# A change to a kernel

A Trainium2 kernel in Tile. Each change is traced through the code before it is run; then its result is given, and at the end why.

## The inputs

From the reference program:

~~~python
kernel_name = 'mk_cond_seq_d1_seqx_r2_8b4419'
_drawn_inputs = setup_inputs
def setup_inputs(seed: int=0):
    np.random.seed(seed)
    _w = jnp.asarray
    def _rec_inputs():
        import jax
        import jax.numpy as jnp
        _rk = jax.random.key(seed)
        x = -0.0003929 + 0.9999 * jax.random.normal(jax.random.fold_in(_rk, 1), (4, 1024, 512), jnp.float32)
        _lenS = 1024 - jax.random.randint(jax.random.fold_in(_rk, 7), (4,), 0, max(1, 1024 // 4) + 1, jnp.int32)
        _lenS2 = 1024 - jax.random.randint(jax.random.fold_in(_rk, 8), (4,), 0, max(1, 1024 // 4) + 1, jnp.int32)
        cond_256 = -0.0209273 + 1.04763 * jax.random.normal(jax.random.fold_in(_rk, 11), (4, 128), jnp.float32)
        return (x, cond_256)
    x, cond_256 = _rec_inputs()
    def _L0_cond_setup():
        import jax, jax.numpy as jnp
        import numpy as np
        EPS = 1e-06
        def act_quant(x):
            scale = 127.0 / jnp.clip(jnp.max(jnp.abs(x), axis=-1, keepdims=True), 1e-05, None)
            return jnp.clip(jnp.round(x * scale), -128.0, 127.0) / scale
        def weight_quant(w):
            scale = 1.0 / jnp.clip(jnp.mean(jnp.abs(w)), 1e-05, None)
            return jnp.clip(jnp.round(w * scale), -1.0, 1.0) / scale
        key = jax.random.key(seed)
        k0, k1, k2, k3, k4 = jax.random.split(key, 5)
        B, S, D, FF, C = (4, 2048, 512, 2048, 128)
        return {'x': jax.random.normal(k0, (B, S, D), jnp.float32), 'cond': jax.random.normal(k1, (B, C), jnp.float32), 'norm_w': jax.random.normal(k2, (D, C), jnp.float32) * 0.02, 'up_w': jax.random.normal(k3, (2 * FF, D), jnp.float32) * 0.02, 'down_w': jax.random.normal(k4, (D, FF), jnp.float32) * 0.02}
    _L0_cond_all = _L0_cond_setup()
    _L0_cond_in = {k: v for k, v in _L0_cond_all.items() if k in ('norm_w', 'up_w', 'down_w')}
    del _L0_cond_all
    return {'x': x, 'cond_256': cond_256, 'L0_cond_norm_w': _L0_cond_in['norm_w'], 'L0_cond_up_w': _L0_cond_in['up_w'], 'L0_cond_down_w': _L0_cond_in['down_w']}
def setup_inputs(seed=0):
    import zlib
    import numpy as np
    out = dict(_drawn_inputs(seed))
    spreads = {}
    factors = {}
    for name, (base, spread) in spreads.items():
        noise = np.random.default_rng([zlib.crc32(name.encode()), seed]).standard_normal(out[name].shape)
        drawn = base * np.exp(spread * noise) if base else spread * noise
        out[name] = jnp.asarray(drawn.astype(out[name].dtype))
    for name, factor in factors.items():
        out[name] = (out[name] * factor).astype(out[name].dtype)
    return out
~~~

## The kernel

This version passes the check below. Parts that the changes do not touch are left out, as marked.

~~~python
from contextlib import ExitStack
from itertools import islice, zip_longest
import concourse.bass as bass
import concourse.tile as tile
from concourse import bass_isa, mybir
from concourse.masks import make_identity
from concourse._compat import with_exitstack
F32 = mybir.dt.float32
F16 = mybir.dt.float16
BF16 = mybir.dt.bfloat16
F8 = mybir.dt.float8e4
I32 = mybir.dt.int32
# ... lines 13 to 39 left out
):
    nc = tc.nc
    PE, ACT, DVE, POOL, SP = nc.tensor, nc.scalar, nc.vector, nc.gpsimd, nc.sync
    B, S, D = x.shape
    C = cond.shape[1]
    FF = down_w.shape[1]
    TOK = 512
# ... lines 47 to 49 left out
    NJ = FF // P
    xf = x.flatten_outer_dims()
    of = out.flatten_outer_dims()
    xv = xf.rearrange("(b h a r) d -> b a r h d", b=B, h=2, a=NA)
    cpool = ctx.enter_context(tc.tile_pool(name="const", bufs=1))
    sm = ctx.enter_context(tc.tile_pool(name="small", bufs=2))
    wpool = ctx.enter_context(tc.tile_pool(name="work", bufs=2))
# ... lines 57 to 82 left out
    for n in (1, 2, 4, 8, 16):
        DVE.tensor_scalar(col[:, n : 2 * n], col[:, :n], float(n), None, ALU.add)
# ... lines 85 to 128 left out
    def bank(tag, bufs, shape=None, name=None):
# ... lines 130 to 165 left out
    def cond_largest(b0, b1):
        v = scT[:, :, b0:b1]
        if b0 == 0:
            DVE.tensor_scalar(v, v, 1.0, None, ALU.add)
# ... lines 170 to 174 left out
    def cond_over(mx, b0, b1, tag):
        pm = bank(tag, {"po": 3}.get(tag, 2), [B, P], f"pm_{b0}")[: b1 - b0]
# ... lines 177 to 195 left out
    def cond_spread(dg, b0, b1, tag):
        n = b1 - b0
        pd = bank(tag, {"po": 3}.get(tag, 2), [P, B], f"pd_{b0}")[:, :n]
# ... lines 199 to 231 left out
    def wn(j):
        if j in W_HERE:
            return R[:, 1, W_HERE[j] : W_HERE[j] + 2 * D].rearrange("p (t d) -> p t d", t=2)
        return H[:, W_EARLY.get(j, W_SLOT[j % 3])]
# ... lines 236 to 243 left out
    def row_place(j):
        return H[:, ROW_SLOT.get(j, 15 + j % 2)]
    def w_largest(j, t0=0, t1=2):
        t = slice(t0, t1)
        am = sm.tile([P, 2], F32, name=f"wam_{j}_{t0}", tag="wam")[:, t]
        if j >= BY_SUM:
            for n in range(2):
                jk = row_place(j).bitcast(F16)[:, n, :D]
                ACT.activation(
                    jk, wn(j)[:, n], AF.Abs, scale=0.5 / W_UP, accum_out=am[:, n : n + 1]
                )
            return am
        DVE.tensor_reduce(am, wn(j)[:, t], AX.X, ALU.max, apply_absolute_value=True)
        return am
    def w_factor_steps(j, am, t0=0, t1=2):
        t = slice(t0, t1)
        if j >= BY_SUM:
            DVE.tensor_tensor(w_pow[:, :, 0].bitcast(I32), am.bitcast(I32), emask, ALU.bitwise_and)
            yield
            DVE.tensor_reduce(sw[:, j], w_pow, AX.X, ALU.max)
        else:
            pow2_floor(am)
            yield
            DVE.scalar_tensor_tensor(sw[:, j, t], am, 2.0**-100, undo_up[:, t], ALU.max, ALU.mult)
# ... lines 268 to 274 left out
    def w_factor(j, am, t0=0, t1=2):
        in_turn(w_factor_steps(j, am, t0, t1))
    def w_range(j, t0=0, t1=2):
        w_factor(j, w_largest(j, t0, t1), t0, t1)
    def w_gain(j):
        if j < 3:
            DVE.tensor_tensor(sg0[:, j, :], sw[:, j, :], dx[:, 0:1].to_broadcast([P, 2]), ALU.mult)
        elif j % 2 == 0 or j == NJ - 1:
            c = slice(j - 1, j + 1)
            ACT.activation(sg0[:, c], sw[:, c], AF.Copy, scale=dx[:, 0:1])
    ROWS = 2
    LATE = 6
    def w_scale(j, ts=(1, 0), eng=None):
        eng = eng or (ACT if j >= ROWS else POOL)
        for t in ts:
            w, r = wn(j)[:, t], iv[j][:, t : t + 1]
            if eng is ACT:
                ACT.activation(w, w, AF.Copy, scale=r)
# ... lines 293 to 338 left out
    def s_sum(j, n, eng=POOL):
        v = wn(j).rearrange("p t (n f) -> p t n f", n=2)
        a11, a12, a21, a22 = v[:, 1, 0], v[:, 1, 1], v[:, 0, 0], v[:, 0, 1]
        o, m, l, op = (
            (0, a21, a22, ALU.add), (2, a11, a21, ALU.subtract),
# ... lines 344 to 360 left out
    def s_low(j, n, eng=POOL):
# ... lines 362 to 421 left out
        jk = wpool.tile([P, HF], BF16, name=f"djk_{n}", tag="gm" if n >= D_HERE else "sc", bufs=1)
        ACT.activation(jk, d_part(n), AF.Abs, accum_out=wsum[:, n : n + 1])
    def d_total():
        DVE.tensor_reduce(wmean, wsum, AX.X, ALU.add)
        POOL.partition_all_reduce(wmean, wmean, P, bass_isa.ReduceOp.add)
# ... lines 427 to 438 left out
    def d_round(n):
        ACT.activation(dn[n], dn[n], AF.Copy, scale=wsc, bias=MAGIC)
# ... lines 441 to 456 left out
    def rsqrt(ssq, rs, eng=POOL):
        eng.tensor_scalar(ssq, ssq, 1.0 / D, EPS, ALU.mult, ALU.add)
        POOL.tensor_tensor(rs, ssq, neghalf[:, : rs.shape[-1]], ALU.pow)
    class Tokens:
        def __init__(self, b, a, at=None, nx_at=None):
            self.b, self.a = b, a
            if at is None:
                if b == 1 and a % 2:
                    v = wpool.tile([P, 2 * TOK], F32, name=f"xa_{b}_{a}", tag="am", bufs=1)
# ... lines 466 to 469 left out
            else:
                v = h_slots(at, 2)
# ... lines 472 to 492 left out
        def scale(self, sc, h):
# ... lines 494 to 496 left out
            else:
                ACT.activation(xn, xn, AF.Copy, scale=r)
                POOL.tensor_tensor(xn, xn, sc, ALU.mult)
        def sum(self, n, eng=POOL):
            xn, xt = self.xn, self.xt
            b11, b21 = xn[:, 0, :HALF], xn[:, 0, HALF:]
            b12, b22 = xn[:, 1, :HALF], xn[:, 1, HALF:]
            o, m, l, op = (
                (3, b22, b12, ALU.subtract), (1, b12, b11, ALU.subtract),
                (2, xt[:, 3], b11, ALU.add), (0, b21, xt[:, 2], ALU.subtract),
            )[n]
            eng.tensor_tensor(xt[:, o], m, l, op)
        def scale_and_sum(self, sc):
            for h in range(2):
                self.scale(sc, h)
            for n in range(4):
                self.sum(n)
# ... lines 514 to 557 left out
    def product(c, g, ps, start, stop, n0=0, n1=6):
# ... lines 559 to 561 left out
        for n, (w, l, k) in list(enumerate(TERMS))[n0:n1]:
# ... lines 563 to 567 left out
    def plain(j, t, h, ps):
# ... lines 569 to 574 left out
        for n, (w, l, k) in enumerate(terms):
# ... lines 576 to 580 left out
    def t0_whole(m, k0, h, eng=DVE):
        v = XP[:, :, k0 : k0 + 2, h * TOK : (h + 1) * TOK]
        eng.tensor_tensor(TMP[m], v[:, 0], v[:, 1], ALU.add)
# ... lines 584 to 607 left out
    def half_gelu(j, h):
        t1 = wpool.tile([P, TOK], F32, name=f"g_{j}_{h}", tag="t1")
        ACT.activation(t1, halves[j, h][0], AF.Gelu, scale=gain(j, 1))
        halves[j, h].append(t1)
    def half_value(j, h):
        tag = ("po", 3) if j == WHOLE and not h else ("E", 2)
        halves[j, h].append(bank(*tag, name=f"pv_{j}_{h}"))
# ... lines 615 to 618 left out
    def plain_first(between):
# ... lines 620 to 625 left out
        for n, (t, w, l, k) in enumerate(order):
# ... lines 627 to 635 left out
        ACT.activation(t1, ps[1], AF.Gelu, scale=gain(0, 1))
        DVE.scalar_tensor_tensor(h_half(0, 0), ps[0], gain(0, 0), t1, ALU.mult, ALU.mult)
    live = {}
    class Slot:
# ... lines 640 to 642 left out
        def first(self):
            if self.g == LAST * NJ + TWO.stop:
# ... lines 645 to 666 left out
        def second_gelu(self):
            self.t1 = wpool.tile([P, TOK], F32, name=f"t1_{self.g}", tag="t1")
            ACT.activation(self.t1, self.B, AF.Gelu, scale=gain(self.g, 1))
# ... lines 670 to 677 left out
        def gate_sum(self):
            DVE.tensor_tensor(self.t2, self.E, self.t2, ALU.add)
        def gate_gelu(self):
            ACT.activation(self.t2, self.t2, AF.Gelu, scale=gain(self.g, 1))
        def value(self):
            product(6, self.g, self.A, False, True)
        def value_sum(self):
            DVE.tensor_tensor(self.v, self.A, self.v, ALU.add)
# ... lines 686 to 690 left out
    LAST = B - 1
# ... lines 692 to 711 left out
    def two_load(c, m):
        r, n = two_raw(c, m), PLACE[c]
        for i in range(2):
            j = block(LAST * NJ + 2 * m + i)
# ... lines 716 to 720 left out
    def two_tokens(c, eng):
        f, o = two["f"], two["T", c]
        t = t_view(LAST)[:, :, c]
        v = [t[:, :, n].rearrange("p a k t -> p k a t") for n in range(2)]
        b11, b12, b21, b22 = (f[:, n] for n in range(4))
        def whole():
            w = f.rearrange("p (k h) t -> p k (h t)", k=2).rearrange("p k (a t) -> p k a t", t=P)
            eng.tensor_tensor(w, v[0], v[1], ALU.add)
        def sums():
            eng.tensor_tensor(b22, b22, b12, ALU.subtract)
            eng.tensor_tensor(b12, b12, b11, ALU.subtract)
            eng.tensor_tensor(b11, b22, b11, ALU.add)
            eng.tensor_tensor(b21, b21, b11, ALU.subtract)
# ... lines 734 to 737 left out
        return whole, sums, high, low
    def two_weights(c, m):
# ... lines 740 to 743 left out
        w = g.rearrange("p (j k) f -> p j (k f)", j=2)
        def sums():
            POOL.tensor_tensor(w, r[:, :, 0], r[:, :, 1], ALU.add)
            POOL.tensor_tensor(a11, a11, a21, ALU.subtract)
            POOL.tensor_tensor(a21, a21, a22, ALU.add)
            POOL.tensor_tensor(a22, a22, a11, ALU.subtract)
            POOL.tensor_tensor(a12, a12, a22, ALU.subtract)
        def split():
            ACT.copy(o[:, :, 0], g)
            POOL.tensor_tensor(o[:, :, 1], g, o[:, :, 0], ALU.subtract)
        return sums, split
    class Inner:
        def __init__(self, c, m, Z, out, uv):
            self.c, self.m, self.Z, self.out = c, m, Z, out
            self.u, self.v = uv[:, 0], uv[:, 1]
        def weight(self, name, w):
            if name in IN_W:
                return two["W", self.c][:, IN_W.index(name), w]
            r = two_raw(self.c, self.m)[:, int(name[1]) - 1, w]
            return r.rearrange("p (k f) -> p k f", k=2)[:, int(name[2]) - 1]
        def tokens(self, name, l):
            if name in IN_T:
                v = two["T", self.c][:, IN_T.index(name), l]
                return v.rearrange("p (a t) -> p a t", t=P)
            h, k = int(name[2]) - 1, int(name[1]) - 1
            return t_view(LAST)[:, 2 * h : 2 * h + 2, self.c, l, k, :]
        def product(self, a, b, bank, half, start=False):
            o = bank[:, half * HALF : (half + 1) * HALF].rearrange("p (a t) -> p a t", t=P)
            for n, (w, l) in enumerate(((1, 0), (0, 1), (0, 0))):
                PE.matmul(
                    o, self.weight(a, w), self.tokens(b, l), start=start and n == 0, stop=n == 2,
                    skip_group_check=True,
                )
        def first(self):
            self.product("A11", "B11", self.Z, 1, True)
            self.product("S3", "T3", self.Z, 0, True)
        def first_copy(self):
            m1 = self.Z[:, HALF:].rearrange("p (y o) -> p y o", y=1).to_broadcast([P, 2, HALF])
            ACT.copy(self.out.rearrange("p (y o) -> p y o", y=2), m1)
            ACT.copy(self.v, self.Z[:, :HALF])
        def second(self):
            self.product("A22", "T4", self.Z, 0)
            self.product("S2", "T2", self.out, 1)
            self.product("A12", "B21", self.out, 0)
        def second_copy(self):
            ACT.copy(self.u, self.out[:, HALF:])
        def third(self):
            self.product("S1", "T1", self.out, 1)
        def lower_left(self, o):
            DVE.tensor_tensor(o[:, :HALF], self.Z[:, :HALF], self.u, ALU.add)
        def lower_right(self, o):
# ... lines 795 to 801 stand in the diff
        live[g + 1] = o
        run, ran = even, odd
        more = m + 1 < TWO.stop // 2
        w0 = two_weights(0, m + 1) if more else (nothing,) * 2
        w4 = two_weights(4, m + 1) if more else (nothing,) * 2
        e.A = po_bank(f"A_{g}")
        z4 = po_bank(f"Z4_{g}")
        z0 = po_bank(f"Z0_{g}")
        e.E = bank("E", 2, name=f"E_{g}")
        o.A = bank("A", 2, name=f"A_{g + 1}")
        o.v = wpool.tile([P, TOK], F32, name=f"v_{g + 1}", tag="v")
        uv = wpool.tile([P, 2, HALF], F32, name=f"uv_{g}", tag="t1")
        p0 = Inner(0, m, z0, e.A, uv)
        p4 = Inner(4, m, z4, e.E, two["uv", 4])
        p0.first()
        p4.first()
        p0.first_copy()
        p4.first_copy()
        prev.gate()
        prev.gate_sum()
        run("x")
        p0.second()
        p4.second()
        w0[0]()
        p0.second_copy()
        p4.second_copy()
        if more:
            two_load(4, m + 1)
        p0.third()
        p0.lower_left(o.A)
        p0.lower_right(o.A)
        prev.third(0, 3)
        p4.third()
        p4.lower_left(o.v)
        p4.lower_right(o.v)
        prev.gate_gelu()
        p0.fourth()
        prev.third(3, 6)
        e.first_copy()
        w0[1]()
        p4.fourth()
        w4[0]()
        prev.value_out()
        prev.third_out()
        run("y")
        e.fifth()
        e.fifth_copy()
        e.v = two["v"]
        ACT.copy(e.v, e.E)
        e.second()
        e.second_gelu()
        run("z")
        e.value()
        e.value_sum()
        o.first_copy()
        if m + 2 < TWO.stop // 2:
            two_load(0, m + 2)
        even("loads")
        e.gate()
        e.gate_sum()
        ran("x")
        o.fifth()
        o.fifth_copy()
        o.E = bank("E", 2, name=f"E_{g + 1}")
        ACT.copy(o.E, o.v)
        e.gate_gelu()
        e.value_out()
        w4[1]()
# ... lines 870 to 876 stand in the diff
        o.value_sum()
        ran("z")
        odd("loads")
    def slot(
        g, x=nothing, y=nothing, z=nothing, early=nothing, mid=(nothing,) * 3, late=nothing
    ):
        up = g < B * NJ
        prev = live.pop(g - 1, None)
        if up:
            cur = live[g] = Slot(g)
            cur.first()
            cur.first_copy()
            early()
            cur.fourth()
            cur.fourth_copy()
            cur.second()
            cur.second_gelu()
        prev.third()
        prev.third_out()
        x()
        if up:
            cur.fifth()
            cur.fifth_copy()
        mid[0]()
        y()
        prev.gate()
        prev.gate_sum()
        mid[1]()
        prev.gate_gelu()
        if up:
            cur.value()
            cur.value_sum()
        mid[2]()
        prev.value_out()
        late()
        z()
    def pair_max(b, i, h):
        v = h_slots(b * NJ + 2 * i, 2)[:, :, h].rearrange("p j t -> p t j")
        m = m_view(b, h)
        if i == 0:
            return [lambda: DVE.tensor_reduce(m, v, AX.X, ALU.max, apply_absolute_value=True)]
        gm = []
        def largest():
            gm.append(wpool.tile([P, TOK], F32, name=f"gm_{b}_{i}_{h}", tag="gm", bufs=1))
            DVE.tensor_reduce(gm[0], v, AX.X, ALU.max, apply_absolute_value=True)
        return [largest, lambda: DVE.tensor_tensor(m, m, gm[0], ALU.max)]
    ready = sm.tile([P, 1], F32, name="ready", bufs=1)
    DVE.memset(ready, 0.0)
    def get_ready():
        POOL.partition_all_reduce(ready, ready, P, bass_isa.ReduceOp.max)
    def am_tile(b):
        return wpool.tile([P, 2 * TOK], F32, name=f"am_{b}", tag="am", bufs=1)
    def token_max(b, h, am):
        c = slice(h * TOK, (h + 1) * TOK)
        POOL.partition_all_reduce(am[:, c], m_view(b, h), P, bass_isa.ReduceOp.max)
    def token_scale(h, am):
        c = slice(h * TOK, (h + 1) * TOK)
        yield 0.5, lambda: DVE.tensor_scalar(
            am[:, c], am[:, c], 1e-5, 1.0 / 127.0, ALU.max, ALU.mult
        )
        def part(n):
            c = slice(n * P, (n + 1) * P)
            return lambda: DVE.reciprocal(am[:, c], am[:, c])
# ... lines 940 to 942 left out
    def token_row(h, am):
        few = sm.tile([P, TOK // FOLD], F32, name=f"few_{h}", tag="few")[:FOLD]
        v = am[0:1, h * TOK : (h + 1) * TOK]
# ... lines 946 to 948 left out
        row = wpool.tile([P, TOK], F32, name=f"row_{h}", tag="gm", bufs=1)[0:1]
# ... lines 950 to 953 left out
    def token_spread(b, h, row, am):
        c = slice(h * TOK, (h + 1) * TOK)
        POOL.partition_broadcast(am[:, c], row, P)
        SP.dma_start(out=am_dram[b : b + 1, c], in_=row)
    def token_turn(b, am, h0=0, h1=2):
        c = slice(h0 * TOK, h1 * TOK)
        SP.dma_start(out=am_dram[b : b + 1, c], in_=am[0:1, c])
# ... lines 961 to 968 left out
    def grid_of(b, i, h):
        g = b * NJ + 2 * i
        lo, hi = sorted((block(g), block(g + 1)))
# ... lines 972 to 974 left out
    def quant_scale(b, i, h, s, eng=DVE):
        v, _ = grid_of(b, i, h)
        r = s[:, h * TOK : (h + 1) * TOK].rearrange("p (o t) -> p o t", o=1)
        eng.tensor_tensor(v, v, r.to_broadcast([P, 2, TOK]), ALU.mult)
    def quant_round(b, i, h):
        v, q = grid_of(b, i, h)
        DVE.tensor_scalar(q, by_tile(v), MAGIC, MAGIC, ALU.add, ALU.subtract)
    def quant_up(b, i, h):
        v, _ = grid_of(b, i, h)
        ACT.activation(v, v, AF.Copy, bias=MAGIC)
    def quant_down(b, i, h):
        v, q = grid_of(b, i, h)
        ACT.activation(q, by_tile(v), AF.Copy, bias=-MAGIC)
# ... lines 988 to 1005 left out
    def down_end(b, h, a, po, xr, dq, c=slice(None), eng=SP):
        n = h * NA + a
        DVE.scalar_tensor_tensor(xr, po, dq[:, n : n + 1], xr, ALU.mult, ALU.add)
        eng.dma_start(out=of[rows_of(b, h, a), c], in_=xr)
    class Pair:
# ... lines 1011 to 1017 left out
        def sum1(self, place):
            self.s[1] = place.bitcast(BF16)
            DVE.tensor_tensor(self.s[1], self.part(1, 0), self.part(1, 1), ALU.add)
        def sums(self, place2=None, place4=None):
            a11, a12, a21 = self.part(0, 0), self.part(0, 1), self.part(1, 0)
            self.s[2] = place2.bitcast(F16) if place2 is not None else self.part(0, 0, F16)
            self.s[4] = place4.bitcast(F16) if place4 is not None else self.part(0, 1, F16)
            DVE.tensor_tensor(a21, a11, a21, ALU.subtract)
            DVE.tensor_tensor(self.s[2], self.s[1], a11, ALU.subtract)
            DVE.tensor_tensor(self.s[4], a12, self.s[2], ALU.subtract)
            self.s[3] = a21
# ... lines 1029 to 1045 left out
        def third(self, xrs, dq, now=True):
# ... lines 1047 to 1051 left out
            self.apart = not now
            if now:
# ... lines 1054 to 1071 left out
        def onto(self, h, v, c):
            n = h * NA + self.a
            xr = self.xrs[h][:, c]
            DVE.scalar_tensor_tensor(xr, v, self.dq[:, n : n + 1], xr, ALU.mult, ALU.add)
# ... lines 1076 to 1096 left out
    def rsqrt_root(n, m):
        z = sm.tile([P, m], F32, name=f"newton_{n}", bufs=1)
        ACT.activation(z, ssq0[:, n : n + m], AF.Sqrt, scale=1.0 / D, bias=eps)
        return z
    def rsqrt_steps(n, m, z):
# ... lines 1102 to 1105 left out
        DVE.tensor_scalar(ms, t, 1.0 / D, EPS, ALU.mult, ALU.add)
# ... lines 1107 to 1111 left out
        DVE.scalar_tensor_tensor(y, z, 1.5, y, ALU.add, ALU.mult)
    def first_scale(n, eng):
        r = rs0[:, n : n + 1]
        if eng is ACT:
            ACT.activation(X0[:, n], X0[:, n], AF.Copy, scale=r)
# ... lines 1117 to 1122 left out
    def first_high(h, k, pt):
        c = slice(h * TOK, (h + 1) * TOK)
        ACT.activation(XP[:, 0, k, c], pt, AF.Copy, scale=scT[:, k, 0:1])
# ... lines 1126 to 1165 left out
    am = w_largest(0, 1, 2)
    root = rsqrt_root(2, 2)
    factor = w_factor_steps(0, am, 1, 2)
# ... lines 1169 to 1239 left out
    def keep(name, f):
        def go(*at):
            made[name] = f(*at)
        return go
    def range_of(j):
        ams[j] = w_largest(j)
    def lm(i, h, n):
        if n == 0:
            made["m", i, h] = pair_max(0, i, h)
# ... lines 1249 to 1251 left out
    T0_SUMS = [
        lambda: t0_sum(3, 3, 1, ALU.subtract), lambda: t0_sum(1, 1, 0, ALU.subtract),
        lambda: t0_sum(0, 3, 0, ALU.add), lambda: t0_sum(2, 2, 0, ALU.subtract),
# ... lines 1255 to 1258 left out
    BOTH = (POOL, DVE)
    STEPS = {
# ... lines 1261 to 1282 left out
        "t_root": lambda a: toks[a].root(), "t_scale": lambda a, h: toks[a].scale(made["sc"], h),
        "t_sum": lambda a, n, e=0: toks[a].sum(n, BOTH[e]), "t_high": lambda a, n: toks[a].high(n),
        "t_low": lambda a, n: toks[a].low(DVE, n), "t_turn": lambda a, n: toks[a].turn(n),
        "max": lm, "o_whole": lambda m, k, h: t0_whole(m, k, h, POOL),
# ... lines 1287 to 1297 left out
    def take(steps):
        for step in steps.split():
            name, *at = step.split(".")
            STEPS[name](*map(int, at))
# ... lines 1302 to 1342 left out
        slot.9.6 w_gain.12 t_high.1.1 slot.9.7 slot.8.5 w_scale.12.0 slot.8.10 slot.9.11 slot.9.8 s_spill.10.0
        slot.9.12 rows_low.11 slot.9.9 max.3.0.1 slot.8.13 s_sum.11.0 s_sum.11.2 s_high.11.0 s_low.11.0.1
        t_low.1.1 s_sum.11.3 s_high.11.1 slot.8.14 slot.10.0 slot.10.1 s_turn.10.0 w_scale.12.1 t_high.1.0
        slot.10.2 max.2.1.0 slot.8.11 rows_high.12 s_spill.10.2 slot.8.8 s_turn.10.1 slot.8.12 slot.10.4
        slot.10.6 s_spill.8.1 slot.8.9 s_turn.11.0 slot.10.5 slot.9.15 s_sum.12.0 t_sum.1.3 s_sum.12.2.1
        slot.10.3 t_sum.1.1 t_high.1.2 s_low.11.1 s_spill.9.1 s_high.12.0 max.2.1.1 t_square.2.1 rows_low.12
        t_low.1.0 t_low.1.2 slot.10.13 slot.10.14 s_spill.11.0 max.3.1.0 slot.10.10 rows_turn.11 s_low.12.0
        t_square.2.0 s_sum.12.3 t_root.2 slot.11.0 s_sum.12.1.1 slot.10.7 slot.11.1 slot.8.15 slot.10.8
        s_spill.11.2 slot.10.9 slot.11.6 s_high.12.1 w_range.13 slot.11.4 s_low.12.1 max.3.1.1 w_factor.13
        s_turn.11.1 slot.11.5 slot.11.2 slot.10.11 w_scale.13.1 rows_turn.12 slot.12.0 w_range.14 w_scale.13.0
        slot.11.3 t_scale.2.0 s_spill.11.1 slot.11.7 s_sum.13.0 s_turn.12.0 s_sum.13.2 rows_high.13 slot.11.13
        slot.11.10 t_scale.2.1 t_sum.2.1 t_sum.2.0.1 w_factor.14 w_load.15 w_gain.14 s_spill.10.1 s_sum.13.3
        s_spill.12.2 w_scale.14.0 slot.11.14 slot.12.1 slot.10.12 rows_low.13 slot.11.11 slot.11.12 slot.10.15
        slot.12.2 slot.12.4 s_turn.12.1 t_turn.1.1 t_turn.1.0 s_sum.13.1.1 slot.12.6 t_sum.2.2 rows_turn.13
        s_high.13.0 slot.12.5 slot.11.8 t_sum.2.3.1 w_scale.14.1 slot.11.15 slot.12.7 slot.12.13 rows_high.14
        s_spill.12.0 slot.11.9 slot.12.3 s_low.13.0 s_turn.13.0 s_sum.14.0.1 slot.13.0 w_range.15 w_factor.15
        gains s_high.13.1 w_scale.15.0 s_low.13.1 slot.12.14 slot.12.10 max.4.0.0 s_sum.14.1.1 slot.13.1
        s_sum.14.2 s_high.14.0 s_sum.14.3 slot.13.2 slot.13.3 max.4.0.1 s_low.14.0.1 t_turn.1.2 t_high.2.2
        slot.13.4 slot.13.5 rows_low.14 slot.12.8 s_turn.13.1 w_scale.15.1 s_high.14.1 t_load.3 t_low.2.2
        t_high.2.0 s_low.14.1 slot.13.10 t_high.2.1 slot.12.9 s_turn.14.0 rows_high.15 slot.13.13 slot.13.6
        rows_turn.14 s_spill.12.1 t_square.3.0 t_square.3.1 slot.12.11 t_low.2.0 t_turn.2.0 slot.13.7 slot.13.14
        s_sum.15.0.1 s_sum.15.2.1 s_high.15.0 rows_low.15 slot.12.12 slot.12.15 slot.13.8 w_gain.15 s_sum.15.1.1
        t_root.3 slot.14.0 s_low.15.0 s_turn.14.1 t_scale.3.0 t_scale.3.1 t_sum.3.0 slot.14.2 slot.14.1
        slot.14.4 slot.14.6 t_sum.3.1.1 slot.14.5 slot.13.9 t_high.3.0 t_low.3.0 slot.13.11 slot.14.13 t_low.2.1
        slot.14.3 rows_turn.15 s_sum.15.3 slot.14.14 slot.15.0 s_high.15.1 max.5.0.0 t_sum.3.2 max.5.0.1
        t_turn.2.2 slot.14.10 slot.14.11 t_sum.3.3 slot.14.7 t_high.3.2 slot.15.1 s_turn.15.0 slot.14.8
        t_turn.2.1 slot.15.2 slot.14.12 t_low.3.2 s_low.15.1 slot.14.15 t_high.3.1 t_turn.3.0 max.4.1.0
        s_turn.15.1 t_turn.3.2 slot.13.12 t_low.3.1 slot.15.4 max.4.1.1 slot.14.9 max.5.1.0 t_turn.3.1 d_fetch.0
        d_fetch.4 slot.15.5 slot.15.3 max.5.1.1 slot.15.6 d_fetch.1 slot.15.13 slot.15.14 d_fetch.2 slot.13.15
        max.6.1.0 max.6.1.1 slot.15.7 s_spill.3.2 d_fetch.3 s_spill.14.0 max.6.0.0 s_spill.2.2 d_fetch.5
        max.6.0.1
    """
    plain_first({6: second_part, 16: second_slot})
    take(FIRST_BATCH)
    PIECES = [
        (0, 0), (0, 1), (1, 0), (1, 1), (2, 0), (2, 1), (3, 1), (4, 1), (5, 1), (6, 1), (7, 1),
        (3, 0), (4, 0), (5, 0), (6, 0), (7, 0),
    ]
    BY_VECTOR = {(0, 0), (0, 1), (1, 0), (4, 0), (6, 0), (7, 0), (7, 1)}
    MORE = {(2, 1), (3, 1), (5, 0), (4, 1), (3, 0)}
    DOWN = {10: 0, 11: 1, 12: 2, 13: 3}
    SLOT_US = 9.07
    PAIR_US = 6.2 - 5.1
    D_SUM_AT = {(1, 9): ((0,), (2,)), (1, 10): ((1, 3), ())}
    D_SUM_US = 2.3
    OWN_US = 3.0
    KEPT_US = {7: 3.0, 8: 3.0}
    class Filler:
        def __init__(self):
            self.items = []
        def add(self, slot, cost, f, due=None):
# ... lines 1394 to 1405 stand in the diff
                    continue
                del self.items[n]
                budget -= cost
                f(now)
            return budget
    AFTER = {"x": "y", "y": "z"}
    def after(now, n=1):
        j, p = now
        for _ in range(n):
            j, p = (j, AFTER[p]) if p in AFTER else (j + 1, "x")
        return j, p
    def add_pair(dve, act, b, i, h, at, then=None):
        steps = pair_max(b, i, h)
        for n, f in enumerate(steps):
            def go(now, f=f, last=n == len(steps) - 1):
                f()
                if last and then:
                    then(now)
# ... lines 1424 to 1458 stand in the diff
            v = wpool.tile([P, 2, D], F32, name="sq_0", tag="xn", bufs=1)
            u = wpool.tile([P, 4, HALF], F32, name="sr_0", tag="xt", bufs=1)
            u = u.rearrange("p n d -> p (n d)")
            spare.append(u[:, D:])
            return v[:, 0], v[:, 1], u[:, :D]
        if a == 1:
            v = wpool.tile([P, C_ALL, 2, HALF], F16, name="sq_1", tag="nx", bufs=1)
            v = v.rearrange("p c l d -> p (c l d)").bitcast(F32)
            return [v[:, n * D : (n + 1) * D] for n in range(3)]
# ... lines 1468 to 1481 stand in the diff
        dve, act = Filler(), Filler()
        if b > 1:
            gains(b)
        am = am_tile(b - 1)
        dq = state[b - 1] = sm.tile([P, 2 * NA], F32, name=f"dq_{b}", tag="dq")
        if b == 1:
            for at, f, n in D_LATE:
                act.add(at, 1.1, lambda now, f=f, n=n: f(n))
        last_pair = NJ // 2 - 1
        for h in range(2):
            add_pair(
                dve, act, b - 1, last_pair, h, (0, "xz"[h]),
                lambda now, h=h: token_max(b - 1, h, am),
            )
        for h in range(2):
            for cost, f in token_scale(h, am):
# ... lines 1498 to 1512 stand in the diff
            steps[2, "x"] = [(fs[2], (0, 1.06))]
        if b + 1 < B:
            sc = []
            steps[3, "z"] = [(lambda b=b, sc=sc: sc.append(cond_load_scale(b + 1)), (0, 0))]
            steps[5, "z"] = [(lambda b=b, sc=sc: cond_bring(b + 1, sc[0]), (0.4, 0))]
            p0 = b * NJ + 12
            plan = [
                (None, p0, ((6, "z"), (7, "x"), (7, "y"), (9, "y"), (10, "x"), (10, "z"))),
                (p0 + 4, None, ((9, "y"), (10, "x"), (10, "y"), (11, "y"), (12, "x"), (12, "x"))),
                (None, None, ((10, "y"), (11, "x"), (11, "y"), (13, "x"), (13, "y"), (13, "z"))),
                (p0 + 2, p0 + 4, ((9, "z"), (12, "x"), (12, "y"), (14, "x"), (14, "y"), (14, "z"))),
            ]
            for a, (at, nx_at, places) in enumerate(plan):
                def make(a=a, at=at, nx_at=nx_at, b=b):
                    toks[a] = Tokens(b + 1, a, at, nx_at)
                    toks[a].load()
                fs = [
                    make,
                    lambda a=a: toks[a].norm(),
                    lambda a=a, sc=sc: toks[a].scale_and_sum(sc[0]),
                    lambda a=a: toks[a].high(),
                    lambda a=a: toks[a].low(DVE),
                    lambda a=a: toks[a].turn(),
                ]
                costs = ((0, 0), (0, 1.6), (0, 1.5), (0, 2.1), (2.6, 0), (0, 0))
                for place, f, c in zip(places, fs, costs):
                    steps.setdefault(place, []).append((f, c))
        def step(j):
            nonlocal bring_dq
            g = b * NJ + j
            in_pair = in_two(g)
            xrs = pair = None
            down = b + 1 < B and j in DOWN
            if down:
                pair, a = pairs[j], DOWN[j]
                xrs = [down_load(b - 1, h, a) for h in range(2)]
            early_sums, late_sums = D_SUM_AT.get((b, j), ((), ()))
# ... lines 1550 to 1578 stand in the diff
                if p == "x":
# ... lines 1580 to 1586 stand in the diff
                if b + 1 == B and j == 0:
                    two_tokens(0, POOL)[2]()
                if b + 1 == B and j == TWO.start - 1:
                    two_weights(0, TWO_1)[1]()
                    two_weights(4, TWO_1)[0]()
                if down:
                    pair.first([po_bank(f"po_{b}_{a}_{n}") for n in range(3)])
                    pair.sums(None, h_slots(g)[:, 0, 1])
                d_sums(early_sums)
            def next_pair():
                if b + 1 < B and j + 1 in DOWN:
                    pairs[j + 1] = Pair(b - 1, DOWN[j + 1])
                    pairs[j + 1].sum1(h_slots(g + 1)[:, 0, 0])
            def more_sums():
                next_pair()
                d_sums(late_sums)
            mid = [nothing] * 3
            if j + 1 == min(DOWN):
                mid[0] = more_sums
            if b + 1 == B and j == TWO.start - 1:
                mid[0] = lambda: (two_load(0, TWO_1 + 1), two_weights(4, TWO_1)[1]())
            if down:
                mid = [
                    lambda: (next_pair(), pair.third(xrs, dq, b == 1), d_sums(late_sums)),
                    pair.fourth,
                    lambda: (loads(), pair.fifth()),
                ]
            def loads():
                if NJ + KEPT <= g + 2 < B * NJ:
                    s_load_x(g + 2)
                if NJ + KEPT <= g + 1 < B * NJ:
# ... lines 1618 to 1626 stand in the diff
                bring_dq = token_undo(b - 1, dq)
            if j == 6 + 2 * (b + 1 == B):
                bring_dq()
            if b + 2 == B and j == NJ - 1:
                two_places()
                for c in (0, 4):
                    two_load(c, TWO_1)
                for f in two_tokens(0, POOL)[:2]:
                    f()
            if j == NJ - 1:
                get_ready()
            elif b == 1 and j == 0:
                get_ready()
            if in_pair:
                return run
            slot(g, lambda: run("x"), lambda: run("y"), lambda: run("z"), early, mid)
            if not down:
                loads()
            if b + 1 == B and j == 1:
                two_weights(0, TWO_1)[0]()
            if b + 1 == B and j == 2:
                two_tokens(4, POOL)[3]()
            return None
        bring_dq = None
        j = 0
# ... lines 1652 to 1661 stand in the diff
    b = B - 1
    am = am_tile(b)
    dq = sm.tile([P, 2 * NA], F32, name="dq_end", tag="dq")
    last = NJ // 2 - 1
    XO = SXY.rearrange("p s c w f -> p (s c w f)").bitcast(F32)
    OLD_AT = {(0, 1): 1792, (1, 1): 2304, (0, 2): 2816, (1, 2): 0, (0, 3): 512}
    old_x = {}
    def old_load(h, a):
        if (h, a) in OLD_AT:
            at = OLD_AT[h, a]
            xr = XO[:, at : at + D]
            SP.dma_start(out=xr, in_=xf[rows_of(b - 1, h, a), :])
        else:
            xr = down_load(b - 1, h, a)
        old_x[h, a] = xr
    old = [pairs[a] for a in range(3)] + [Pair(b - 1, 3)]
    spare.append(XO[:, 1024 : 1024 + D])
    def old_banks(a):
        if a % 2 == 0:
            return [po_bank(f"po_{b}_{a}_{n}") for n in range(3)]
        if a == 3:
            k3 = bank("E", 2, name=f"po_{b}_{a}_2")
            return [bank(t, 2, name=f"po_{b}_{a}_{n}") for n, t in enumerate("AE")] + [k3]
        return [bank(t, 1 if t == "B" else 2, name=f"po_{b}_{a}_{t}") for t in "BAE"]
    def old_first(a):
        old[a].first(old_banks(a))
    def old_third(a):
        old[a].third([old_x[h, a] for h in range(2)], state[b - 1])
    for at in ((0, 0), (1, 0), (0, 1), (1, 1), (0, 2)):
        old_load(*at)
    old_first(0)
    def half_max(h):
        for f in pair_max(b, last, h):
            f()
        token_max(b, h, am)
    def first_half():
        half_max(0)
        few = token_row(0, am)
        old_third(0)
# ... lines 1701 to 1706 stand in the diff
        old[3].sums(*spare[1:])
        token_spread(b, 0, row, am)
    def half_steps(h):
        for i in range(NJ // 2):
            yield lambda i=i: quant_scale(b, i, h, am)
            if i in ((1, 4, 7) if h else (2, 7)):
                yield lambda i=i: quant_round(b, i, h)
            else:
                def rounds(i=i):
                    quant_up(b, i, h)
                    quant_down(b, i, h)
                yield rounds
    XR = R[:, (b - 1) % 2, 0 : 2 * NA * D].rearrange("p (n d) -> p n d", d=D)
    def last_loads():
        for n in range(2 * NA):
            SP.dma_start(out=XR[:, n], in_=xf[rows_of(b, n // NA, n % NA), :])
    work = list(half_steps(0))
    def do(*ns):
        for n in ns:
            work[n]()
    slot(B * NJ, x=first_half, mid=(nothing, lambda: (old_first(2), do(0)), nothing))
    for at in ((1, 2), (0, 3)):
        old_load(*at)
    old_load(1, 3)
    old[1].fourth()
    do(1, 2)
    old_third(2)
    quant_up(b, 1, 0)
    old[1].fifth()
    old_first(3)
    do(4)
    half_max(1)
    few = token_row(1, am)
    quant_down(b, 1, 0)
    old[2].fourth()
    old_third(3)
    do(5)
    old[2].fifth()
    do(6)
    old[3].fourth()
    row = token_fold(1, few)
    do(7, 8)
    token_spread(b, 1, row, am)
    last_loads()
    do(*range(9, 16))
    work = list(half_steps(1))
    bring_dq = [token_undo(b, dq, 0, 1)]
    for h in range(2):
        if h == 0:
            pos = [po_bank(f"po_end_0_{a}") for a in range(3)] + [bank("E", 2, name="po_end_0_3")]
        else:
            pos = [bank(t, 1 if t == "B" else 2, name=f"po_end_1_{n}") for n, t in enumerate("ABEA")]
        ys = [2] * (NA - 1) + [1 if h else 2]
        cut = NJ - 4
        for j in range(0, cut, 2):
            for a in range(NA):
                down_mm(b, h, a, pos[a][:, : HALF * ys[a]], (j, j + 1), 0, ys[a])
            if h == j == 0:
                old[3].fifth()
# ... lines 1766 to 1770 left out
        work = []
        if h == 0:
            bring_dq.append(token_undo(b, dq, 1, 2))
# ... lines 1774 to 1784 left out
def kernel(**inputs):
# ... lines 1786 to 1792 left out
    for name in _INS:
        a = _np.ascontiguousarray(inputs[name])
        arrays[f"in_{name}_dram"] = a
        args.append(nc.dram_tensor(f"in_{name}_dram", a.shape, _mybir.dt.from_np(a.dtype), kind="ExternalInput").ap())
    for i, (shape, dtype) in enumerate(_OUTS):
        dt = _mybir.dt.from_np(_np.dtype(dtype))
        args.append(nc.dram_tensor(f"out_{i}_dram", shape, dt, kind="ExternalOutput").ap())
# ... lines 1800 to 1804 left out
~~~

## The check

Each version is built for the chip and then run in the instruction-level simulator with its race detector on. The run must end, and the outputs must be finite and agree with the reference within bounds. A version can fail by a data race, a semaphore race, a deadlock, NaN or inf, wrong values, a read of memory that it has not written, or a refusal by the build. The simulator fills memory that was never written with NaN and refuses most reads of bytes that still belong to an earlier tile. Tile gives a tile its slot at its first write; tiles of one tag take their slots in the order in which the code first writes them, while other ready work may be reordered; a deadlock over slots is found when the kernel is built.

## Change 1, to the kernel above

~~~diff
--- before.py
+++ after.py
@@ -795,7 +795,7 @@
             DVE.tensor_tensor(o[:, HALF:], self.out[:, HALF:], self.v, ALU.add)
         def fourth(self):
             self.product("S4", "B22", self.out, 1)
-    def two_slots(g, even, odd, sums):
+    def two_slots(g, even, odd):
         m = g % NJ // 2
         prev = live.pop(g - 1)
         e, o = Slot(g), Slot(g + 1)
@@ -870,7 +870,6 @@
         o.second()
         o.second_gelu()
         ran("y")
-        sums()
         e.third()
         e.third_out()
         o.value()
@@ -1394,12 +1393,10 @@
             self.items.append((slot, cost, f, due))
         def run(self, now, budget):
             n = 0
-            must = sum(1 for m, item in enumerate(self.items) if now in [i[3] for i in self.items[m:]])
             while n < len(self.items):
                 slot, cost, f, due = self.items[n]
                 assert due is None or now <= due, (now, due)
-                must -= 1
-                if slot > now or (cost > budget and must < 0):
+                if slot > now or (cost > budget and due != now):
                     n += 1
                     if slot <= now:
                         break
@@ -1424,35 +1421,17 @@
             dve.add(at, 1.25 if n == 0 else 0.72, go)
     def add_pieces(dve, act, b, s, pieces, at):
         by_vector = BY_VECTOR if b else BY_VECTOR | MORE
-        if b + 2 == B:
-            by_vector, pieces = {(0, 0), (0, 1), (6, 0), (7, 0)}, sorted(pieces)
-        def rounds(i, h, at, end):
-            act.add(at, 1.05, lambda now: quant_up(b, i, h), end)
-            act.add(at, 1.05, lambda now: quant_down(b, i, h), end)
         for i, h in pieces:
-            if b + 2 == B and (i, h) in BY_POOL:
-                j = BY_POOL[i, h]
-                by_pool.setdefault(j, []).append(lambda i=i, h=h: quant_scale(b, i, h, s, POOL))
-                rounds(i, h, (j + 1, "x"), (2 * i + 3 - h, "xz"[h]) if i < 6 else (14, "y"))
-                continue
             slot = min(2 * i + 2, min(DOWN) - (2 if h else 1))
-            end = (slot, "z" if (i, h) in by_vector else "x"), (slot, "y")
-            if b + 2 == B:
-                slot = min(2 * i + 3, 13)
-                end = ((slot, "x"), (slot, "y")) if h == 0 else ((slot - 1, "z"), (slot, "x"))
-                if (i, h) in by_vector:
-                    end = end[1:]
-                if i == 0:
-                    end = ((2, "z"), (3, "y"))[h : h + 1]
-            def go(now, i=i, h=h, end=end):
+            def go(now, i=i, h=h, slot=slot):
                 quant_scale(b, i, h, s)
                 if (i, h) in by_vector:
                     quant_round(b, i, h)
                 else:
-                    act.add(after(now), 1.05, lambda now: quant_up(b, i, h), end[-1])
-                    act.add(after(now), 1.05, lambda now: quant_down(b, i, h), end[-1])
+                    act.add(after(now), 1.05, lambda now: quant_up(b, i, h), (slot, "y"))
+                    act.add(after(now), 1.05, lambda now: quant_down(b, i, h), (slot, "y"))
             cost = 1.29 + (0.8 if (i, h) in by_vector else 0)
-            dve.add(((at, (3, "x")) + ((4, "y"),) * 6)[i] if b + 2 == B else at, cost, go, end[0])
+            dve.add(at, cost, go, (slot, "z" if (i, h) in by_vector else "x"))
     spare = []
     def old_places(a):
         if a == 0:
@@ -1468,14 +1447,44 @@
         v = h_slots(B * NJ, 2).rearrange("p s h t -> p (s h) t")
         spare.append(v[:, 3])
         return [v[:, n] for n in range(3)]
-    SUMS_AT = {13: (2,), 14: (0,), 15: (1,)}
     def old_sums(a):
         pairs[a] = Pair(B - 2, a)
         places = old_places(a)
         pairs[a].sum1(places[0])
         pairs[a].sums(*places[1:])
-    BY_POOL = {(2, 1): 4, (3, 1): 6, (4, 1): 8, (5, 1): 8, (6, 1): 10, (7, 1): 10}
-    by_pool = {}
+    def largest(i, h, am):
+        for f in pair_max(LAST, i, h):
+            f()
+    def whole_piece(i, h, am):
+        quant_scale(LAST - 1, i, h, am)
+        quant_round(LAST - 1, i, h)
+    f_of = {
+        "max": largest,
+        "piece": whole_piece,
+        "scale": lambda i, h, am: quant_scale(LAST - 1, i, h, am, POOL),
+        "up": lambda i, h, am: quant_up(LAST - 1, i, h),
+        "down": lambda i, h, am: quant_down(LAST - 1, i, h),
+        "old": lambda a, h, am: old_sums(a),
+    }
+    TWO_PLAN = [
+        (2, "x", "piece", (0, 0)), (2, "z", "piece", (0, 1)),
+        (3, "x", "piece", (1, 0)), (3, "z", "max", (0, 0), (0, 1)), (3, "z", "scale", (1, 1)),
+        (4, "y", "piece", (2, 0)), (5, "x", "max", (1, 0)), (5, "z", "max", (1, 1)),
+        (6, "y", "piece", (3, 0)), (7, "x", "max", (2, 0)), (7, "z", "max", (2, 1)),
+        (8, "y", "piece", (4, 0)), (9, "x", "max", (3, 0)), (9, "z", "max", (3, 1)),
+        (10, "y", "piece", (5, 0)), (11, "x", "max", (4, 0)), (11, "z", "max", (4, 1)),
+        (12, "y", "piece", (6, 0)), (13, "x", "max", (5, 0)), (13, "z", "piece", (7, 0)),
+        (14, "", "old", (0, 0)), (14, "z", "old", (2, 0)),
+        (15, "", "old", (1, 0)), (15, "x", "max", (5, 1)), (15, "z", "max", (6, 0)),
+        (5, "x", "scale", (2, 1), (3, 1)), (7, "x", "scale", (4, 1), (5, 1)),
+        (9, "x", "scale", (6, 1)), (11, "x", "scale", (7, 1)),
+        (5, "x", "up", (1, 1)), (5, "x", "down", (1, 1)),
+        (7, "x", "up", (2, 1)), (7, "x", "down", (2, 1)), (7, "y", "up", (3, 1)),
+        (9, "x", "down", (3, 1)), (9, "x", "up", (4, 1)), (9, "y", "down", (4, 1)),
+        (11, "x", "up", (5, 1)), (11, "x", "down", (5, 1)), (11, "y", "up", (6, 1)),
+        (13, "x", "down", (6, 1)), (13, "x", "up", (7, 1)), (13, "y", "down", (7, 1)),
+    ]
+    PLAN = {}
     state = {}
     bring_dq = None
     for b in range(1, B):
@@ -1498,15 +1507,20 @@
                 dve.add((1, "x"), cost, lambda now, f=f: f())
             if b == 1 and h == 0:
                 dve.add((1, "z"), 0.2, lambda now: d_mean())
-        add_pieces(dve, act, b - 1, am, PIECES, (2, "x"))
-        for i in range(NJ // 2 - 1):
+        if b == LAST:
+            for (j, p, what, *at) in TWO_PLAN:
+                for i, h in at:
+                    PLAN.setdefault((j, p), []).append(lambda f=f_of[what], i=i, h=h, am=am: f(i, h, am))
+        else:
+            add_pieces(dve, act, b - 1, am, PIECES, (2, "x"))
+        for i in range(NJ // 2 - 1) if b < LAST else ():
             for h in range(2):
                 add_pair(dve, act, b, i, h, (2 * i + 3, "x"))
         steps = {}
         pairs = {}
         if b == 1:
             steps[1, "z"] = [(d_total, (0.1, 0))]
-        if b + 1 == B:
+        if b == LAST:
             fs = two_tokens(4, DVE)
             steps[0, "y"] = [(two_tokens(0, DVE)[3], (1.25, 0))]
             steps[1, "z"] = [(fs[0], (1.25, 0)), (fs[1], (1.7, 0))]
@@ -1550,29 +1564,19 @@
             left = SLOT_US + PAIR_US * down - OWN_US + (0.6 if b == 1 else 0.4)
             more = D_SUM_US * len(late_sums) + 0.7 * (j + 1 == min(DOWN) and b + 1 < B)
             left -= D_SUM_US * len(early_sums) + more
-            if b + 1 == B:
-                left -= 3.2 * len(SUMS_AT.get(j, ()))
             if b + 1 < B:
                 left -= KEPT_US.get(j, 0)
             mine = {p: [sum(c[e] for _, c in steps.get((j, p), ())) for e in range(2)] for p in "xyz"}
             left -= sum(mine[p][0] for p in "xyz")
             act_left = {"x": 2.7, "y": 2.2 if down or b == 1 and j in (0, 1, 3, 4, 5, 6) else 1.1, "z": 0}
-            caps = {}
-            if in_pair:
-                left = 100.0
-                caps = {"x": 0.8, "y": 1.3, "z": 2.0} if j % 2 == 0 else {"x": 2.6, "y": 0, "z": 2.0}
-                act_left = {"x": 1.1, "y": 0, "z": 0} if j % 2 == 0 else {"x": 2.2, "y": 2.2, "z": 0}
             def run(p):
                 nonlocal left
                 if p == "loads":
                     loads()
                     return
+                for f in PLAN.get((j, p), ()) if b == LAST else ():
+                    f()
                 if in_pair:
-                    if p == "x":
-                        for f in by_pool.get(j, ()):
-                            f()
-                    dve.run((j, p), caps[p])
-                    act.run((j, p), act_left[p])
                     return
                 for f, _ in steps.get((j, p), ()):
                     f()
@@ -1580,7 +1584,7 @@
                     cap = min(left, 3.9 - 1.2 * (j in (1, 2)) - mine["x"][0] - (0 if down else mine["y"][0] + more))
                     left -= cap - dve.run((j, p), cap)
                 elif p == "z":
-                    left = dve.run((j, p), 9.0 if g + 1 == B * NJ else left)
+                    left = dve.run((j, p), left)
                 if p != "z":
                     act.run((j, p), act_left[p] - mine[p][1])
             def early():
@@ -1618,9 +1622,8 @@
                     s_load_y(g + 1)
                 for f, n in D_MOVES.get(j, ()) if b == 1 else ():
                     f(n)
-            if b + 1 == B and not in_pair:
-                for a in SUMS_AT.get(j, ()):
-                    old_sums(a)
+            for f in PLAN.get((j, ""), ()) if b == LAST else ():
+                f()
             if j == 4:
                 token_turn(b - 1, am)
             if j == 5 + (b + 1 == B):
@@ -1652,10 +1655,7 @@
         while j < NJ:
             run = step(j)
             if run is not None:
-                def sums(j=j):
-                    for a in SUMS_AT.get(j + 1, ()):
-                        old_sums(a)
-                two_slots(b * NJ + j, run, step(j + 1), sums)
+                two_slots(b * NJ + j, run, step(j + 1))
                 j += 1
             j += 1
         assert not act.items and not dve.items, (b, dve.items, act.items)
@@ -1701,6 +1701,7 @@
         old_first(1)
         old[0].fourth()
         old[3].sum1(spare[0])
+        largest(last - 1, 1, am)
         row = token_fold(0, few)
         old_third(1)
         old[0].fifth()
~~~

### Trace

1. Hunks in order.
- `two_slots` loses `sums`, both the parameter and the call after `ran("y")`.
- `Filler.run` loses `must`, so an over-budget item is forced only when its own `due == now`.
- `add_pieces` loses its `b + 2 == B` branches and its POOL route.
- `SUMS_AT`, `BY_POOL` and `by_pool` go. `largest`, `whole_piece`, `f_of`, `TWO_PLAN` and `PLAN` come in.
- For b == LAST the filler no longer holds pieces or that batch's own maxes. `PLAN` calls them in `run(p)` and, under `(j, "")`, in `step`.
- In-pair budgets and the 9.0 cap go.
- `first_half` gains `largest(last - 1, 1, am)`, which uses tag "gm" with one buffer.

2. Names. NJ = 2048/128 = 16 and B = 4, so LAST = 3. `LAST` is assigned above these lines. `for i, h in at` feeds a lambda that binds `i`, `h`, `am` and `f` as defaults, and all six functions take three arguments. The loop rebinds `j`, but `j = 0` follows before the while. `old_sums` looks up `pairs` when called, after `pairs = {}`. No name is missing.

3. Is every maximum taken once? The plan holds (0,0), (0,1), (1,0), (1,1), (2,0), (2,1), (3,0), (3,1), (4,0), (4,1), (5,0) at 13x, (5,1) at 15x and (6,0) at 15z. Pair (6,1) comes from `largest(last - 1, 1, am)` with last = 7, and (7,h) from `half_max`. The (6,1) call precedes `half_max(1)`, whose `token_max` reads `m_view(b, 1)`. The set is complete, and i = 0 initialises each half first.

4. Are those values written when read? In the pair (4,5), `prev.value_out()` and `prev.third_out()` for block 3 come before `run("y")` of 4, and max (1,0) is at 5x. For (5,0) at 13x, block 11 is finished in the first half of pair (12,13). For (6,0) at 15z, block 13 is finished in slot 14, before 15x. For (0,h) at 3z, block 1 is finished in slot 2. Each read follows its writer.

5. Are all sixteen pieces quantised, in order? Whole pieces: (0,0) 2x, (0,1) 2z, (1,0) 3x, (2,0) 4y, (3,0) 6y, (4,0) 8y, (5,0) 10y, (6,0) 12y, (7,0) 13z. Split pieces as scale/up/down: (1,1) 3z/5x/5x; (2,1) 5x/7x/7x; (3,1) 5x/7y/9x; (4,1) 7x/9x/9y; (5,1) 7x/11x/11x; (6,1) 9x/11y/13x; (7,1) 11x/13x/13y. At 5x the list order puts the scales and then (1,1) up before its down. That makes 9 + 7 = 16 with each chain in order.

6. Does a new hidden block overwrite an old piece first? `block` is left out, but the removed deadlines show the limit for i from 1 to 5: half 0 by (2i+3, y), half 1 by (2i+3, x). Those match `e.third_out()` after `ran("y")` and `e.value_out()` after `ran("x")`. First: (1,1) down at 5x, limit 5x, met exactly. Middle: (3,1) down at 9x, limit 9x, also met exactly, and (4,1) at 9y against 11x. Last: (5,1) at 11x against 13x. Piece (0,0) at 2x and (0,1) at 2z precede 2z and 3y.

7. Piece (7,0) at 13z is later than its former limit 13y. Who needed 13y? `old_sums(2)` ran after `ran("y")` of slot 13. It now runs under (14, ""), in `step(14)`, after `two_slots` has ended with `ran("z")`. The removed `left` and 9.0 branch for g + 1 == B * NJ sat after the in-pair return, so 15 is outside the pairs and 14 with it. The later place is therefore consistent with its reader, and (6,1) and (7,1) end at 13x and 13y.

8. `spare` order. Formerly old(2), old(0) gave [v[:, 3], u[:, D:]]; now old(0), old(2) gives [u[:, D:], v[:, 3]]. Both are 512 fp32 columns: u is 4·HALF wide with 2·HALF = D, and `v[:, 3]` is TOK wide. `sum1` and `sums` bitcast whichever they get. XO is appended third, so `sums(*spare[1:])` still receives two places. Nothing breaks by the swap.

9. Tag "gm", one buffer. In `first_half` gm_3_7_0 is written and read, then gm_3_6_1, and after that `token_fold` yields `row`, which lasts until `token_spread`. If the row tile were first written inside `token_row`, gm_3_6_1 would wait on a row still needed later. The call is `token_row` → `few`, `token_fold` → `row`, and `name=f"few_{h}"` is the only tile printed before the omitted header, so the row tile appears to belong to the fold. The cut hides the def line.

10. Are the token factors ready at 2x? `PLAN` runs before `dve.run`, and `token_scale` is still a filler item from (1, "x") with no due. For b = 3 slot 1 has 9.07 − 3.0 + 0.4 − 2.95 = 3.52 µs. Half 0 needs 0.5 plus four reciprocals, fitting if each costs at most about 0.75. Half 1 must be complete before 2z: slot 2x adds min(5.41, 2.7 − 1.06) = 1.64, so 5.16 in all against 1.0 + 8c, or c up to about 0.52. The yielded cost is in lines left out. A 128-column one-per-cycle operation is near 0.3 µs, by the Trainium skill's VectorE page on cycle costs. That page also mentions an iterative divide with a repeat of 8, so a larger cost cannot be excluded. If it were larger, pieces would multiply by unreciprocated scales and values would be wrong.

11. `must` removal for b = 1, 2. A due item behind an unaffordable item without that due would now trip `assert due is None or now <= due`. For b = 2 the pieces through (3,0) sum to 4·2.09 + 8·1.29 = 18.68 µs, against about 6.4 per slot from slot 2, so they finish near slot 5, ahead of the (8, "x") limit where (7,1) could block (3,0). The early (2, "z") limit again depends on the reciprocal cost, and the act items of `D_LATE` are unprinted. This stays open.

12. Pool and engines. The POOL scale on fp32 SBUF operands is the old `quant_scale(..., POOL)` form. GpSimd touches no PSUM here. At 5x the POOL scales of (2,1), (3,1) and the ACT rounds of (1,1) touch different pieces. Tile adds the waits between writers and readers of each piece.

13. Weighing. Coverage, chain order, overwrite limits and the moved sums all close on printed lines. The riskiest new access is `quant_scale(LAST - 1, 0, 1, am)` at 2z, reading factors that the filler must already have produced; the 5.16 µs budget closes it only for a modest reciprocal cost. Second is the weaker forcing in the filler. The forecast is a pass, with wrong values as the main alternative.

Verdict before the run: it passes the check (chance of passing: 70 in 100).

### Result

The version passed the check.

## Why change 1 passed

A near version deadlocked:

~~~text
DeadlockException: Deadlock detected!
Tile gm_3_6_1_6278 (needed by I-6279, InstTensorReduce from kernel.py::920) is waiting for a slot of tag 'gm' of pool 'work' (bufs=1); all of that tag's slots are held by row_0_6274.
If the tiles on a line above must be live at the same time, raise bufs= for their tag or give some of them another tag.
  line 1801, in kernel: with _tile.TileContext(nc) as tc:
~~~

From that version to this one:

~~~diff
--- before.py
+++ after.py
@@ -1702,6 +1702,6 @@
         old[0].fourth()
         old[3].sum1(spare[0])
+        largest(last - 1, 1, am)
         row = token_fold(0, few)
-        largest(last - 1, 1, am)
         old_third(1)
         old[0].fifth()
~~~

The easiest place to break is tag "gm", a single buffer shared by the maximum's scratch tile and the token row. The new `largest(last - 1, 1, am)` runs `pair_max(LAST, 6, 1)`, which writes `gm_3_6_1`, and `row_0` lives from its fold until `token_spread(b, 0, row, am)` reads it. This version puts `largest(last - 1, 1, am)` just before `row = token_fold(0, few)`. The scratch tile is written and consumed into `m` first, and only then does `row_0` take the slot.

The near version had the two lines the other way round. Its message names exactly this: `gm_3_6_1_6278` waits for a slot of 'gm' (bufs=1), held by `row_0_6274`. The row's reader, `token_spread`, comes later in the code than the waiting maximum, and the build found no order that frees the slot. What keeps `token_spread` from being moved ahead is not printed.

The rule is in the message and in the text of the check: one slot, given at first write, in code order per tag. It also shows that the row tile is first written in the fold, since otherwise this version would meet the same wait. The maximum still precedes `half_max(1)`, whose `token_max` reads `m_view(b, 1)`.

On a chip. No chip run of this version is shown, and a pass in the simulator leaves that open.

The trace in hindsight. Step 9 decided it, though it placed the row tile in `token_fold` by a guess over left-out lines; the near message and this pass together confirm the guess.

Step 6 is false in "(3,1) down at 9x, limit 9x": the removed deadline for that `BY_POOL` piece was (8, "z"). The move is later, yet before `e.value_out()`, which follows `ran("x")`. Its general rule "half 1 by (2i+3, x)" is likewise false of the removed deadlines for (2,1), (4,1) and (5,1), which were (6, "z"), (10, "z") and (12, "z"), not 7x, 11x and 13x; of these only (2,1), down at 7x, now comes later than its old deadline, and it too precedes its `e.value_out()`.

Step 7 is false in "It now runs under (14, "")": `old_sums(2)` is at (14, "z"); (14, "") holds a = 0.

Step 10 is false in "min(5.41, 2.7 − 1.06) = 1.64": 1.06 is the ACT entry. The DVE cap is 2.7, the total 6.22 and c up to about 0.65; step 13 repeats 5.16.

The pass settles the doubt of step 11; for step 10 it shows only that the outputs agree with the reference within bounds.

To carry over. When a call is added that takes a scratch tile from a one-buffer tag, list every tile of that tag in code order and check that each one's last use, read or write, comes before the next one's first write, or at least does not wait for that write or, where the engine's order is fixed as by `manual_schedule`, for work behind it on its engine.
